# A change to a kernel

A Trainium2 kernel in raw Bass. Each change is traced through the code before it is run; then its result is given, and at the end why.

## The inputs

The reference program's inputs, by name, type and shape:

~~~text
x: float32 [8, 256, 512]
ctx_2048: float32 [8, 256, 512]
L0_attn_Wq: float32 [512, 2048]
L0_attn_Wk: float32 [512, 512]
L0_attn_Wv: float32 [512, 512]
L0_attn_Wo: float32 [2048, 512]
L0_attn_bo: float32 [512]
L0_xattn_ssm_kernel: float32 [32, 512]
L0_xattn_D: float32 [32]
L0_ffn_w_gate_up: float32 [4096, 512]
L0_ffn_w_proj: float32 [512, 2048]
~~~

## The kernel

This version passes the check below. Parts that the changes do not touch are left out, as marked.

~~~python
from contextlib import ExitStack
import concourse.bass as bass
import numpy as np
from concourse import mybir
F32 = mybir.dt.float32
F16 = mybir.dt.float16
BF16 = mybir.dt.bfloat16
I32 = mybir.dt.int32
ALU = mybir.AluOpType
ACT = mybir.ActivationFunctionType
AX_X = mybir.AxisListType.X
AX_XY = mybir.AxisListType.XY
ABSMAX = bass.bass_isa.ReduceOp.absmax
P = 128
B, S, D = 8, 256, 512
TT = S // P
DB = D // P
NH, NG, DH = 32, 8, 64
REP = NH // NG
QT, KT = NH // 2, NG // 2
KV = NG * DH
CB = NH * DH // P
CAUSAL = S + P
HM, HD = 32, 8
ND = HD // 2 + 1
WRAP = HD + ND - 1
LB = D // P
HID = 4 * D
HB = HID // P
GROUP = 64
AHEAD = 4
WQT = (2 * HID * D + D * HID) // (P * 512) // B
GUT = 2 * HID // P // B
LN_EPS = 1e-5
RMS_EPS = float(np.finfo(np.float32).eps)
ACT_SCALE = 2.0 ** 8
W_TOP = 2.0 ** 13
V_DOWN = 2.0 ** -17
SQ = 32
Q_PIECES, O_PIECES = 4, 8
CAP = 30.0
SLOPES = [float(np.float32(2.0) ** np.float32(-(h + 1) * 8.0 / NH)) for h in range(NH)]
def decoder_layer(nc, x, ctx_pairs, wq, wk, wv, wo, bo, kern, dcoef, w_gu, w_p, rope_cos, rope_sin, dist, ident, head_rows, out):
    x2_d = nc.dram_tensor("x2_scratch", (B * S, D), F32).ap()
    kpad_d = nc.dram_tensor("kernel_padded", (HM, P + D), F32).ap()
    guq_d = nc.dram_tensor("gate_up_ternary", (2 * HID, D), BF16).ap()
    pq_d = nc.dram_tensor("proj_ternary", (D, HID), BF16).ap()
# ... lines 48 to 54 left out
    with ExitStack() as stack:
        def sem(name):
            return stack.enter_context(nc.semaphore(name))
        def sb_in(where):
            return lambda name, shape, dt=F32: where.enter_context(nc.sbuf_tensor(name, shape, dt))
        sb = sb_in(stack)
        bank = stack.enter_context(nc.psum_tensor("bank", [P, 8, 512], F32))
# ... lines 62 to 67 left out
        with ExitStack() as p1:
# ... lines 69 to 71 left out
            hT_hi = sb1("hT_hi", [P, DB, S], F16)
            hT_lo = sb1("hT_lo", [P, DB, S], F16)
            xin = sb1("xin", [P, TT, D])
            wo_raw = sb1("wo_raw", [P, 2, CB // O_PIECES, D])
            ctx_hi = sb1("ctx_hi", [P, CB, S], F16)
            ctx_lo = sb1("ctx_lo", [P, CB, S], F16)
            xres = sb1("xres", [P, TT, D])
            region_o = sb1("region_o", [P, CB * D])
            qT1 = sb1("qT1", [P, QT, S])
            kz = sb1("kz", [P, KT, 2, S])
            v1 = sb1("v1", [P, TT, NG, P])
            parts = sb1("parts", [P, 2, 2, 2, S])
            region_c = sb1("region_c", [P, 3 * REP * CAUSAL])
            cos_s = sb1("cos_s", [P, S])
            sin_s = sb1("sin_s", [P, S])
            dist_s = sb1("dist_s", [P, CAUSAL])
            bo_s = sb1("bo_s", [P, D])
            head_rows_s = sb1("head_rows_s", [P, 2])
            rsum = sb1("rsum", [P, 2 * S])
            rsumT = sb1("rsumT", [P, 2 * S])
            rinv = sb1("rinv", [P, 2 * S // SQ])
# ... lines 93 to 96 left out
            wpow = sb1("wpow", [P, 4])
            winv = sb1("winv", [P, 4])
            wscale = sb1("wscale", [P, 4])
            undo_k = sb1("undo_k", [P, 2])
            undo_qk = sb1("undo_qk", [P, 2])
            undo_o = sb1("undo_o", [P, 1])
            dcol = sb1("dcol", [HM, 1])
            gsum = sb1("gsum", [P, WQT, 512 // GROUP])
# ... lines 105 to 147 left out
        sc = region_c[:].rearrange("p (n h c) -> p n h c", n=3, h=REP)
        kpad = w_bf[0:HM].rearrange("p t n -> p (t n)").bitcast(F32)[:, 0:P + D]
        wffn_parts = wffn[:].rearrange("p t n -> p (t n)").bitcast(BF16).rearrange("p (v t n) -> p v t n", v=2, t=WQT)
        w_by, w_ternary = wffn_parts[:, 0], wffn_parts[:, 1]
        I_K, I_V, I_Q, I_O = range(4)
        q_cols = [slice(c * (NH * DH // Q_PIECES), (c + 1) * (NH * DH // Q_PIECES)) for c in range(Q_PIECES)]
        o_rows = [slice(c * (CB // O_PIECES), (c + 1) * (CB // O_PIECES)) for c in range(O_PIECES)]
        k_cols, v_cols = slice(NH * DH, NH * DH + KV), slice(NH * DH + KV, NH * DH + 2 * KV)
        W_PIECES = {
# ... lines 157 to 161 left out
        FIRST = {I_K: 0, I_V: 1, I_Q: 2, I_O: 2 + Q_PIECES}
        consts_in = sem("consts_in")
        ident_in = sem("ident_in")
        rope_in = sem("rope_in")
# ... lines 166 to 171 left out
        wpiece_done = sem("wpiece_done")
        wmax_done = sem("wmax_done")
        wtop_done = sem("wtop_done")
        wscale_step = sem("wscale_step")
# ... lines 176 to 178 left out
        wo_lo_done = sem("wo_lo_done")
        undo_done = sem("undo_done")
# ... lines 181 to 187 left out
        t_filled = sem("t_filled")
# ... lines 189 to 192 left out
        q_filled = sem("q_filled")
        k_parts = sem("k_parts")
        k_summed = sem("k_summed")
        k_ready = sem("k_ready")
        v_ready = sem("v_ready")
        q_parts = sem("q_parts")
        q_ready = sem("q_ready")
        sc_filled = sem("sc_filled")
        biased = sem("biased")
        tanh_done = sem("tanh_done")
# ... lines 203 to 252 left out
        down_filled = sem("down_filled")
        y_done = sem("y_done")
        out_stored = sem("out_stored")
        N_ROPE, N_CONST = 3, 2
        QUANT_STORES = 16 * (1 + WQT - GUT)
        STEPS = NG + 2
        PREP_AT, TURN_AT = 0, 1
        WO_SCALED = O_PIECES // 2
        OUT_AT, TURN3_AT = 1, 4
        QUANT_STEPS = 11
        THRESHOLDS, DIGITS = 4, 8
        TURN = 512
        GU_TURNS = 2 * HID // TURN
        TURNS = GU_TURNS + HID // TURN
        K_BANK = 4
        def pv_bank(g):
            return 0 if g in (1, 3, 5) else 2 if g == NG - 1 else 6
        passed = sem("passed")
        def wait_apart(eng, signal, value):
            eng.wait_ge(signal, value)
            eng.sem_inc(passed, 1)
        block = stack.enter_context(nc.Block())
        @block.sync
        def _(sp):
            def load_x(b):
                sp.dma_start(xin[:], x_t[b]).then_inc(xin_in, 16)
            def load_residual(b):
                sp.dma_start(xres[:], x_t[b]).then_inc(xres_in, 16)
            def load_ffn(b):
                sp.dma_start(wffn[:, 0:GUT, :], gu_t[b]).then_inc(wffn_in, 16)
                sp.dma_start(wffn[:, GUT:WQT, :].rearrange("p a (c d) -> p (a c) d", d=S), p_t[b]).then_inc(wffn_in, 16)
            def store_ffn(b):
                sp.wait_ge(quant_step, QUANT_STEPS * (b + 1))
                sp.dma_start(guq_t[b], w_ternary[:, 0:GUT, :]).then_inc(quant_stored, 16)
                for t in range(WQT - GUT):
                    sp.dma_start(pq_t[b, :, 2 * t:2 * t + 2, :],
                                 w_ternary[:, GUT + t, :].rearrange("p (c d) -> p c d", d=S)).then_inc(quant_stored, 16)
            def store_x2(b):
                sp.wait_ge(x2_ready, TT * (b + 1))
                sp.dma_start(x2_t[b], xres[:]).then_inc(x2_stored, 16)
            def load_piece(n, dst, src):
                sp.dma_start(dst, src).then_inc(w_in[n], 16)
# ... lines 295 to 297 left out
            load_piece(FIRST[I_V], wv_raw, wv.rearrange("(k p) n -> p k n", p=P))
            sp.dma_start(cos_s[:], rope_cos).then_inc(rope_in, 16)
            sp.dma_start(sin_s[:], rope_sin).then_inc(rope_in, 16)
            sp.dma_start(head_rows_s[:], head_rows).then_inc(rope_in, 16)
            for c in range(Q_PIECES):
                load_piece(FIRST[I_Q] + c, wq_raw[:, :, q_cols[c]], wq.rearrange("(k p) n -> p k n", p=P)[:, :, q_cols[c]])
            sp.dma_start(dist_s[:], dist).then_inc(consts_in, 16)
# ... lines 305 to 307 left out
            def load_wo(c):
                sp.dma_start(wo_raw[:, c % 2], wo.rearrange("(k p) n -> p k n", p=P)[:, o_rows[c], :]).then_inc(wo_in[c % 2], 16)
            load_wo(0)
            load_wo(1)
            sp.wait_ge(t_filled, TT)
            load_x(1)
            sp.wait_ge(kpad_step, 2)
            sp.dma_start(kpad_d, kpad).then_inc(kpad_stored, 16)
            sp.wait_ge(kpad_stored, 16)
            for c in range(2, O_PIECES + 2):
                sp.wait_ge(wpiece_done, Q_PIECES + c - 1)
                load_wo(c % O_PIECES)
            load_residual(0)
            load_ffn(0)
            for c in range(2, O_PIECES):
                sp.wait_ge(wo_lo_done, c - 1)
                load_wo(c)
            def load_head(h, p):
                src = bass.AP(kpad_d.tensor, h * (P + D) + 1, [[1, P], [1, D]])
                sp.dma_start(toep[:, p, :], src).then_inc(toep_in[p], 16)
                sp.dma_start(cpair[:, p], ctx_pairs[h]).then_inc(toep_in[p], 16)
            def turn_over(b):
                store_x2(b - 1)
                sp.wait_ge(x2_stored, 16 * b)
                load_residual(b)
                store_ffn(b - 1)
                sp.wait_ge(quant_stored, QUANT_STORES * b)
                load_ffn(b)
            with sp.Fori(1, B - 1) as b:
                sp.wait_ge(t_filled, TT * (b + 1))
                load_x(b + 1)
                turn_over(b)
            def load_x2(tiles):
                rows = x2_d[tiles.start * P:tiles.stop * P]
                sp.dma_start(x2r[:, tiles, :], rows.rearrange("(n p) d -> p n d", p=P)).then_inc(x2r_in, 16)
            sp.wait_ge(v_filled, TT * B)
# ... lines 344 to 361 left out
        def _(pe):
# ... lines 363 to 402 left out
                    mm.then_inc(v_filled, 1)
            def scores(b, g, first):
                if g == 0:
                    pe.wait_ge(k_ready, 2 * (b + 1))
                if g % 2 == 0:
                    pe.wait_ge(q_ready, NG * b + g + 2)
                if g:
                    pe.wait_ge(biased, NG * b + g)
                elif not first:
                    pe.wait_ge(pv_free, (NG + 1) * b)
                for h in range(REP):
                    q = qT1[:, REP * (g // 2) + h, :]
                    pe.matmul(bank[:, 2 + h, 0:S], kz[:, g // 2, g % 2, 0:P], q, start=True, stop=True)
                    mm = pe.matmul(bank[:, 2 + h, S:CAUSAL], kz[:, g // 2, g % 2, P:S], q[:, P:S], start=True, stop=True)
                    mm.then_inc(sc_filled, 1)
            def values(b, g, last):
                pe.wait_ge(masked, NG * b + g + 1)
# ... lines 420 to 443 left out
            def attend(b, first=False, last=False):
                for step in range(STEPS):
                    if step < NG:
                        scores(b, step, first)
                    if step < TT and not first:
                        output(b - 1, step)
                    if step >= 2:
                        values(b, step - 2, last)
                    if step == NG and not last:
                        project_keys(b + 1)
                    if step == NG + 1 and not last:
                        project_queries(b + 1, range(0, 2))
                    if step == TURN_AT and not last:
                        for i in range(TT):
                            turn(b + 1, i)
                if not last:
                    project_queries(b + 1, range(2, NG))
                    project_values(b + 1)
# ... lines 462 to 572 left out
        def _(act):
            def high(b, i):
                act.wait_ge(t_filled, TT * b + i + 1)
                act.activation(hT_hi[:, :, i * P:(i + 1) * P], bank[:, i, :].rearrange("p (k s) -> p k s", k=DB),
                               ACT.Copy, scale=ACT_SCALE).then_inc(hT_hi_done, 1)
            def project(b, at=0):
                for i in range(TT):
                    act.wait_ge(v_filled, TT * b + i + 1)
                    act.activation(v1[:, i, :, 0:DH], bank[:, at + i, :].rearrange("p (g c) -> p g c", g=NG),
                                   ACT.Copy, scale=V_DOWN).then_inc(v_ready, 1)
            def high_weight(n, c):
                raw, hi, _ = W_PIECES[n][c]
                act.wait_ge(wscale_step, 4 * (n + 1))
                if n == I_O:
                    act.wait_ge(wo_in[c % 2], 16 * (O_PIECES // 2 + c // 2 + 1))
                    act.activation(raw, raw, ACT.Copy, scale=wscale[:, n:n + 1]).then_inc(wo_scaled, 1)
                    act.wait_ge(wo_scaled, c + 1)
                    act.copy(hi, raw).then_inc(w_hi_done, 1)
                else:
                    act.activation(hi, raw, ACT.Copy, scale=wscale[:, n:n + 1]).then_inc(w_hi_done, 1)
            def take_sums(b, g, first):
                for o in range(2):
                    act.wait_ge(pv_filled, 2 * (NG * b + g) + o + 1)
                    if o == 0 and (g or not first):
                        act.wait_ge(rsum_turned, NG * b + g)
                    last = act.copy(rsum[o * DH:(o + 1) * DH], bank[DH:P, pv_bank(g) + o, :])
                last.then_inc(sums_copied, 1)
            def high_ctx(b, g):
                act.wait_ge(pv_free, (NG + 1) * b + g + 2)
                act.activation(ctx_hi[:, 2 * g:2 * g + 2, :], ctx32[:, g % 2], ACT.Copy).then_inc(ctx_hi_done, 1)
            def round_share(f):
                act.wait_ge(wffn_in, 32 * (f + 1))
                act.copy(w_bf[:], wffn[:]).then_inc(w_rounded, 1)
            def spread(f, what, step):
# ... lines 607 to 609 left out
            def attend(b, first=False, last=False):
                for step in range(STEPS):
                    if step == 0 and not first:
                        round_share(b - 1)
                    if step == 1 and not first:
                        spread(b - 1, gscale, DIGITS)
                    if step >= 3:
                        take_sums(b, step - 3, first)
                    if step < NG:
                        s = sc[:, step % 3].rearrange("p h c -> p (h c)")
                        act.wait_ge(biased, NG * b + step + 1)
                        act.activation(s, s, ACT.Tanh, scale=1.0 / (DH ** 0.5 * CAP)).then_inc(tanh_done, 1)
                        act.wait_ge(tanh_done, NG * b + step + 1)
                        act.activation(s, s, ACT.Exp, scale=CAP).then_inc(exp_done, 1)
                    if step == 0 and not first:
                        spread(b - 1, gthr, THRESHOLDS)
                    if first and WO_SCALED < step <= WO_SCALED + O_PIECES // 2:
                        for c in range(2):
                            high_weight(I_O, 2 * (step - WO_SCALED - 1) + c)
                    if step >= 4:
                        high_ctx(b, step - 4)
                    if step == TURN_AT and not last:
                        for i in range(TT):
                            high(b + 1, i)
                take_sums(b, NG - 1, first)
                high_ctx(b, NG - 2)
                high_ctx(b, NG - 1)
                if not last:
                    project(b + 1)
            high_weight(I_K, 0)
            for i in range(TT):
# ... lines 641 to 643 left out
            project(0, at=2)
            for c in range(Q_PIECES):
                high_weight(I_Q, c)
            act.wait_ge(w_lo_done, FIRST[I_O])
            attend(0, first=True)
            with act.Fori(1, B - 1) as b:
                attend(b)
# ... lines 651 to 716 left out
        def _(dve):
# ... lines 718 to 724 left out
            def prepare(b):
                dve.wait_ge(xin_in, 16 * (b + 1))
                for i in range(TT):
                    statistics(xin[:, i, :], i, TT * b + i)
            def prepared(b):
                for i in range(TT):
                    standardise(xin[:, i, :], xin[:, i, :], i, b, ln_done)
# ... lines 732 to 736 left out
            def rotate(n, u, cos, sin, parts_done):
                src = bank[:, u, :].rearrange("p (t s) -> p t s", t=2)
                def table(t, rows):
                    return t[rows].unsqueeze(1).to_broadcast([rows.stop - rows.start, 2, S])
                dve.tensor_tensor(parts[:, n, 0], src, table(cos, slice(0, P)), ALU.mult)
                lower, upper = slice(0, DH), slice(DH, P)
                dve.tensor_tensor(parts[lower, n, 1], src[upper], table(sin, upper), ALU.mult)
                dve.tensor_tensor(parts[upper, n, 1], src[lower], table(sin, lower), ALU.mult).then_inc(parts_done, 1)
            def rotate_keys(b, first=False):
                if not first:
                    dve.wait_ge(q_ready, NG * b)
                for u in range(2):
                    dve.wait_ge(k_filled, 2 * b + u + 1)
                    rotate(u, K_BANK + u, cos_s, sin_s, k_parts)
            def sum_keys(b):
                for u in range(2):
                    dve.wait_ge(k_parts, 2 * b + u + 1)
                    dve.tensor_tensor(parts[:, u, 0], parts[:, u, 0], parts[:, u, 1], ALU.add).then_inc(k_summed, 1)
                for u in range(2):
                    dve.wait_ge(k_summed, 2 * b + u + 1)
                    for v in range(2):
                        last = dve.tensor_scalar(kz[:, 2 * u:2 * u + 2, v, :], parts[:, u, 0], undo_qk[:, v:v + 1], None, ALU.mult)
                    last.then_inc(k_ready, 1)
            def rotate_queries(b, units):
                for u in units:
                    dve.wait_ge(q_filled, NG * b + u + 1)
                    if u < 2:
                        dve.wait_ge(k_ready, 2 * b + u + 1)
                    else:
                        dve.wait_ge(q_ready, NG * b + u - 1)
                    rotate(u % 2, u % 2, cos_s, sin_s, q_parts)
            def bias(b, g):
                for h in range(REP):
                    dve.wait_ge(sc_filled, REP * (NG * b + g) + h + 1)
                    last = dve.scalar_tensor_tensor(sc[:, g % 3, h, :], dist_s[:], SLOPES[REP * g + h],
                                                    bank[:, 2 + h, 0:CAUSAL], ALU.mult, ALU.add)
                last.then_inc(biased, 1)
# ... lines 774 to 802 left out
            def largest_of_piece(n, c):
                if n == I_O:
                    dve.wait_ge(wo_in[c % 2], 16 * (c // 2 + 1))
                else:
                    dve.wait_ge(w_in[FIRST[n] + c], 16)
                raw = W_PIECES[n][c][0]
                if len(W_PIECES[n]) == 1:
                    dve.tensor_reduce(wmax[:, n:n + 1], raw, AX_XY, ALU.max, apply_absolute_value=True).then_inc(wmax_done, 1)
                else:
                    dve.tensor_reduce(wmax_piece[:, FIRST[n] - 2 + c:FIRST[n] - 1 + c], raw, AX_XY, ALU.max,
                                      apply_absolute_value=True).then_inc(wpiece_done, 1)
            def largest_of_pieces(n):
                first, end = FIRST[n] - 2, FIRST[n] - 2 + len(W_PIECES[n])
                dve.wait_ge(wpiece_done, end)
                dve.tensor_reduce(wmax[:, n:n + 1], wmax_piece[:, first:end], AX_X, ALU.max).then_inc(wmax_done, 1)
            def find_scale(n):
                dve.wait_ge(wtop_done, n + 1)
                one = slice(n, n + 1)
                dve.tensor_scalar(wpow[:, one].bitcast(I32), wtop[:, one].bitcast(I32), 0x7F800000, None,
                                  ALU.bitwise_and).then_inc(wscale_step, 1)
                dve.wait_ge(wscale_step, 4 * n + 1)
                dve.tensor_scalar(wpow[:, one], wpow[:, one], 2.0 ** -100, 2.0 ** 100, ALU.max, ALU.min).then_inc(wscale_step, 1)
                dve.wait_ge(wscale_step, 4 * n + 2)
                dve.reciprocal(winv[:, one], wpow[:, one]).then_inc(wscale_step, 1)
                dve.wait_ge(wscale_step, 4 * n + 3)
                dve.tensor_scalar(wscale[:, one], winv[:, one], W_TOP, None, ALU.mult).then_inc(wscale_step, 1)
            def low_weight(n, c):
                raw, hi, lo = W_PIECES[n][c]
                dve.wait_ge(w_hi_done, FIRST[n] + c + 1)
                dve.scalar_tensor_tensor(lo, raw, wscale[:, n:n + 1], hi, ALU.mult, ALU.subtract).then_inc(w_lo_done, 1)
# ... lines 833 to 842 left out
            def statistics2(n):
                step = 2 * B * TT + 2 * n
                dve.bn_stats(ln2_stats[:, n, :], x2r[:, n, :]).then_inc(ln_step, 1)
                dve.wait_ge(ln_step, step + 1)
                dve.bn_aggr(ln2_mv[:, n, :], ln2_stats[:, n, :]).then_inc(ln_step, 1)
# ... lines 848 to 877 left out
            def attend(b, first=False, last=False):
                for step in range(STEPS):
                    if step < NG:
                        bias(b, step)
                    if step == PREP_AT and not last:
                        prepare(b + 1)
                    if step == PREP_AT + 1 and not last:
                        prepared(b + 1)
                    if step == TURN_AT + 1 and not last:
                        for i in range(TT):
                            low(b + 1, i)
                    if step == 0 and not first:
                        find_thresholds(b - 1)
                        find_digits(b - 1)
                    if step == 1 and not first:
                        scale_digits(b - 1)
                    if step < TT and not first:
                        output(b - 1, step)
                    if step >= 3:
                        normalise(b, step - 3, first)
                    if step == NG and not last:
                        rotate_keys(b + 1)
                    if step == NG + 1 and not last:
                        sum_keys(b + 1)
                        rotate_queries(b + 1, range(0, 2))
                    if last and step >= STEPS - B + 1:
                        if step == STEPS - B + 1:
                            dve.wait_ge(x2r_in, 16)
                        if step == STEPS - 1:
                            dve.wait_ge(x2r_in, 32)
                        for n in range(TT):
                            statistics2(TT * (step - STEPS + B - 1) + n)
                    if first:
                        weigh_wo(step)
                normalise(b, NG - 1, first)
                if not last:
                    rotate_queries(b + 1, range(2, NG))
            def undo_scale(dst, src, n):
                dve.tensor_scalar(dst[:], src[:], wpow[:, n:n + 1], 1.0 / (ACT_SCALE * W_TOP), ALU.mult, ALU.mult).then_inc(undo_done, 1)
            prepare(0)
            largest_of_piece(I_K, 0)
            prepared(0)
# ... lines 920 to 924 left out
            find_scale(I_V)
            low_weight(I_V, 0)
            dve.wait_ge(rope_in, 16 * N_ROPE)
            undo_scale(undo_k, head_rows_s, I_K)
            for c in range(Q_PIECES):
                largest_of_piece(I_Q, c)
            largest_of_pieces(I_Q)
            rotate_keys(0, first=True)
            find_scale(I_Q)
            dve.wait_ge(undo_done, 1)
            undo_scale(undo_qk, undo_k, I_Q)
            dve.wait_ge(undo_done, 2)
            dve.memset(kpad[:, 0:P], 0.0).then_inc(kpad_step, 1)
            low_weight(I_Q, 0)
            sum_keys(0)
            for c in range(1, Q_PIECES):
                low_weight(I_Q, c)
                rotate_queries(0, range(2 * c - 2, 2 * c))
            rotate_queries(0, range(NG - 2, NG))
            dve.wait_ge(kern_in, 32)
            dve.tensor_tensor(kpad[:, P:P + 1], kpad[:, P:P + 1], dcol[:], ALU.add).then_inc(kpad_step, 1)
            dve.wait_ge(consts_in, 16 * N_CONST)
            dve.wait_ge(w_lo_done, FIRST[I_Q])
            dve.sem_inc(pv_free, 1)
            attend(0, first=True)
            with dve.Fori(1, B - 1) as b:
# ... lines 951 to 1071 left out
        def _(pool):
            def deviation(n, steps=None, mv=ln_mv, var=ln_var, rstd=ln_rstd, tiles=slice(0, TT)):
                wait_apart(pool, ln_step, 2 * TT * (n + 1) if steps is None else steps)
                v, r = var[:, tiles], rstd[:, tiles]
                pool.tensor_scalar(v, mv[:, tiles, 1], LN_EPS, None, ALU.add).then_inc(var_done, 1)
                pool.wait_ge(var_done, n + 1)
                pool.tensor_tensor(r, v, exponent[:].to_broadcast([P, tiles.stop - tiles.start]), ALU.pow).then_inc(rstd_done, 1)
            def deviation3(b):
                deviation(B + 2 + b, 2 * TT * (2 * B + b + 1))
            def add_parts(b, units):
                for u in units:
                    pool.wait_ge(q_parts, NG * b + u + 1)
                    pool.tensor_tensor(qT1[:, 2 * u:2 * u + 2, :], parts[:, u % 2, 0], parts[:, u % 2, 1], ALU.add).then_inc(q_ready, 1)
            def mask(b, g):
                wait_apart(pool, exp_done, NG * b + g + 1)
                s = sc[:, g % 3]
                for col in (0, S):
                    last = pool.affine_select(s[:, :, col:col + P], s[:, :, col:col + P], pattern=[[0, REP], [1, P]],
                                              compare_op=ALU.is_ge, fill=0.0, base=0, channel_multiplier=-1)
                last.then_inc(masked, 1)
            def low_ctx(b, g):
                pool.wait_ge(ctx_hi_done, NG * b + g + 1)
                pool.tensor_tensor(ctx_lo[:, 2 * g:2 * g + 2, :], ctx32[:, g % 2], ctx_hi[:, 2 * g:2 * g + 2, :],
                                   ALU.subtract).then_inc(ctx_lo_done, 1)
            def largest(n):
                pool.wait_ge(wmax_done, n + 1)
                pool.partition_all_reduce(wtop[:, n:n + 1], wmax[:, n:n + 1], P, ABSMAX).then_inc(wtop_done, 1)
            def attend(b, first=False, last=False):
                for step in range(STEPS):
                    if step < NG:
                        mask(b, step)
                    if step == PREP_AT and not last:
                        deviation(b + 1)
                    if step == WO_SCALED - 1 and first:
                        largest(I_O)
                    if first and WO_SCALED < step <= WO_SCALED + O_PIECES // 2:
                        for c in range(2 * (step - WO_SCALED - 1), 2 * (step - WO_SCALED)):
                            raw, hi, lo = W_PIECES[I_O][c]
                            pool.wait_ge(w_hi_done, FIRST[I_O] + c + 1)
                            pool.tensor_tensor(lo, raw, hi, ALU.subtract).then_inc(wo_lo_done, 1)
                    if step == NG + 1 and not last:
                        add_parts(b + 1, range(0, 2))
                    if step >= 4:
                        low_ctx(b, step - 4)
                for n in range(2):
                    low_ctx(b, NG - 2 + n)
                    if not last:
                        add_parts(b + 1, range(n + 2, n + 3))
                if not last:
                    add_parts(b + 1, range(4, NG))
            pool.memset(exponent[:], -0.5).then_inc(fills, 1)
            pool.memset(v1[:, :, :, DH:P], 1.0).then_inc(fills, 1)
            pool.wait_ge(fills, 1)
            deviation(0)
            for n in (I_K, I_V, I_Q):
                largest(n)
            add_parts(0, range(NG))
            attend(0, first=True)
            with pool.Fori(1, B - 1) as b:
                attend(b)
# ... lines 1132 to 1180 left out
def shape_constants():
    inv_freq = (1.0 / np.float32(10000.0) ** (np.arange(0, DH, 2, dtype=np.float32) / np.float32(DH))).astype(np.float32)
    freqs = inv_freq[:, None] * np.arange(S, dtype=np.float32)[None, :]
    cos = np.tile(np.cos(freqs).astype(np.float32), (4, 1))
    sin = np.tile(np.sin(freqs).astype(np.float32), (4, 1))
    sin[P // 2:] *= -1.0
    t, s = np.arange(P)[:, None], np.arange(S)[None, :]
    dist = np.concatenate([-np.abs(s - t), -np.abs(s[:, P:] - t - P)], axis=1).astype(np.float32)
    second = np.arange(P) // (DH // 2) % 2
    rows = np.stack([1 - second, second], axis=1).astype(np.float32)
    return cos, sin, dist, np.eye(P, dtype=np.float32), rows
def kernel(x, ctx_2048, L0_attn_Wq, L0_attn_Wk, L0_attn_Wv, L0_attn_Wo, L0_attn_bo, L0_xattn_ssm_kernel, L0_xattn_D,
           L0_ffn_w_gate_up, L0_ffn_w_proj):
    import concourse.bacc as bacc
    from concourse.bass_utils import run_bass_kernel_spmd
    def by_tiles(w, heads):
        w = np.asarray(w)
        return w.reshape(D, KT, 2, heads, DH // 2, 2).transpose(0, 1, 3, 5, 2, 4).reshape(D, -1)
    c = np.asarray(ctx_2048).reshape(B, HM, HD, LB, P).transpose(1, 4, 3, 0, 2)[:, ::-1]
    c = np.concatenate([c, c[..., 0:WRAP - HD]], axis=-1).reshape(HM, P, LB * B, WRAP)
    cos, sin, dist, ident, rows = shape_constants()
    arrays = {
        "x": x, "ctx_pairs": c, "wq": by_tiles(L0_attn_Wq, REP), "wk": by_tiles(L0_attn_Wk, 1), "wv": L0_attn_Wv, "wo": L0_attn_Wo,
        "bo": L0_attn_bo, "kern": L0_xattn_ssm_kernel, "dcoef": L0_xattn_D, "w_gu": L0_ffn_w_gate_up, "w_p": L0_ffn_w_proj,
        "rope_cos": cos, "rope_sin": sin, "dist": dist, "ident": ident, "head_rows": rows,
    }
    arrays = {n: np.ascontiguousarray(a) for n, a in arrays.items()}
    nc = bacc.Bacc("TRN2", target_bir_lowering=False, num_devices=1)
    aps = [nc.dram_tensor(n, a.shape, mybir.dt.from_np(a.dtype), kind="ExternalInput").ap() for n, a in arrays.items()]
    out = nc.dram_tensor("out", (B, S, D), F32, kind="ExternalOutput").ap()
    decoder_layer(nc, *aps, out)
    r = run_bass_kernel_spmd(nc, [arrays], core_ids=[0])
    return r.results[0]["out"]
~~~

## The check

Each version is built for the chip and then run in the instruction-level simulator with its race detector on. The run must end, and the outputs must be finite and agree with the reference within bounds. A version can fail by a data race, a semaphore race, a deadlock, NaN or inf, wrong values, a read of memory that it has not written, or a refusal by the build. The simulator fills memory that was never written with NaN and refuses most reads of bytes that still belong to an earlier tile.

## Change 1, to the kernel above

~~~diff
--- before.py
+++ after.py
@@ -35,12 +35,14 @@
 RMS_EPS = float(np.finfo(np.float32).eps)
 ACT_SCALE = 2.0 ** 8
 W_TOP = 2.0 ** 13
+QK_DOWN = 2.0 ** -16
 V_DOWN = 2.0 ** -17
 SQ = 32
 Q_PIECES, O_PIECES = 4, 8
+RING = 3
 CAP = 30.0
 SLOPES = [float(np.float32(2.0) ** np.float32(-(h + 1) * 8.0 / NH)) for h in range(NH)]
-def decoder_layer(nc, x, ctx_pairs, wq, wk, wv, wo, bo, kern, dcoef, w_gu, w_p, rope_cos, rope_sin, dist, ident, head_rows, out):
+def decoder_layer(nc, x, ctx_pairs, wq, wk, wv, wo, bo, kern, dcoef, w_gu, w_p, rope_cos, rope_sin, dist, ident, out):
     x2_d = nc.dram_tensor("x2_scratch", (B * S, D), F32).ap()
     kpad_d = nc.dram_tensor("kernel_padded", (HM, P + D), F32).ap()
     guq_d = nc.dram_tensor("gate_up_ternary", (2 * HID, D), BF16).ap()
@@ -72,21 +74,20 @@
             hT_hi = sb1("hT_hi", [P, DB, S], F16)
             hT_lo = sb1("hT_lo", [P, DB, S], F16)
             xin = sb1("xin", [P, TT, D])
-            wo_raw = sb1("wo_raw", [P, 2, CB // O_PIECES, D])
+            parts = sb1("parts", [P, RING, 2, 2, S])
+            q_lo = sb1("q_lo", [P, 2, 2, S], F16)
             ctx_hi = sb1("ctx_hi", [P, CB, S], F16)
             ctx_lo = sb1("ctx_lo", [P, CB, S], F16)
             xres = sb1("xres", [P, TT, D])
             region_o = sb1("region_o", [P, CB * D])
-            qT1 = sb1("qT1", [P, QT, S])
-            kz = sb1("kz", [P, KT, 2, S])
+            q_s = sb1("q_s", [P, 2, QT, S], F16)
+            k_s = sb1("k_s", [P, 2, 2, KT, S], F16)
             v1 = sb1("v1", [P, TT, NG, P])
-            parts = sb1("parts", [P, 2, 2, 2, S])
             region_c = sb1("region_c", [P, 3 * REP * CAUSAL])
             cos_s = sb1("cos_s", [P, S])
             sin_s = sb1("sin_s", [P, S])
             dist_s = sb1("dist_s", [P, CAUSAL])
             bo_s = sb1("bo_s", [P, D])
-            head_rows_s = sb1("head_rows_s", [P, 2])
             rsum = sb1("rsum", [P, 2 * S])
             rsumT = sb1("rsumT", [P, 2 * S])
             rinv = sb1("rinv", [P, 2 * S // SQ])
@@ -97,8 +98,8 @@
             wpow = sb1("wpow", [P, 4])
             winv = sb1("winv", [P, 4])
             wscale = sb1("wscale", [P, 4])
-            undo_k = sb1("undo_k", [P, 2])
-            undo_qk = sb1("undo_qk", [P, 2])
+            cap_scale = sb1("cap_scale", [P, 1])
+            dist_scale = sb1("dist_scale", [P, 1])
             undo_o = sb1("undo_o", [P, 1])
             dcol = sb1("dcol", [HM, 1])
             gsum = sb1("gsum", [P, WQT, 512 // GROUP])
@@ -148,6 +149,7 @@
         sc = region_c[:].rearrange("p (n h c) -> p n h c", n=3, h=REP)
         kpad = w_bf[0:HM].rearrange("p t n -> p (t n)").bitcast(F32)[:, 0:P + D]
         wffn_parts = wffn[:].rearrange("p t n -> p (t n)").bitcast(BF16).rearrange("p (v t n) -> p v t n", v=2, t=WQT)
+        wo_raw = wffn[:, 0:4].rearrange("p (v c) n -> p v c n", v=2)
         w_by, w_ternary = wffn_parts[:, 0], wffn_parts[:, 1]
         I_K, I_V, I_Q, I_O = range(4)
         q_cols = [slice(c * (NH * DH // Q_PIECES), (c + 1) * (NH * DH // Q_PIECES)) for c in range(Q_PIECES)]
@@ -193,10 +195,15 @@
         q_filled = sem("q_filled")
         k_parts = sem("k_parts")
         k_summed = sem("k_summed")
-        k_ready = sem("k_ready")
+        k_hi_done = sem("k_hi_done")
+        k_lo_done = sem("k_lo_done")
+        k_in = sem("k_in")
         v_ready = sem("v_ready")
         q_parts = sem("q_parts")
-        q_ready = sem("q_ready")
+        q_summed = sem("q_summed")
+        q_hi_done = sem("q_hi_done")
+        q_lo_done = sem("q_lo_done")
+        q_in = [sem(f"q_in{u}") for u in range(NG)]
         sc_filled = sem("sc_filled")
         biased = sem("biased")
         tanh_done = sem("tanh_done")
@@ -253,7 +260,7 @@
         down_filled = sem("down_filled")
         y_done = sem("y_done")
         out_stored = sem("out_stored")
-        N_ROPE, N_CONST = 3, 2
+        N_ROPE, N_CONST = 2, 2
         QUANT_STORES = 16 * (1 + WQT - GUT)
         STEPS = NG + 2
         PREP_AT, TURN_AT = 0, 1
@@ -298,7 +305,6 @@
             load_piece(FIRST[I_V], wv_raw, wv.rearrange("(k p) n -> p k n", p=P))
             sp.dma_start(cos_s[:], rope_cos).then_inc(rope_in, 16)
             sp.dma_start(sin_s[:], rope_sin).then_inc(rope_in, 16)
-            sp.dma_start(head_rows_s[:], head_rows).then_inc(rope_in, 16)
             for c in range(Q_PIECES):
                 load_piece(FIRST[I_Q] + c, wq_raw[:, :, q_cols[c]], wq.rearrange("(k p) n -> p k n", p=P)[:, :, q_cols[c]])
             sp.dma_start(dist_s[:], dist).then_inc(consts_in, 16)
@@ -311,17 +317,36 @@
             load_wo(1)
             sp.wait_ge(t_filled, TT)
             load_x(1)
+            def group_rows(t, v):
+                return t.rearrange("(e v p) n -> v e p n", e=2, v=2)[v]
+            def place_parts(b):
+                sp.wait_ge(k_lo_done, 2 * (b + 1))
+                for part in range(2):
+                    for v in range(2):
+                        k = k_s[:, part, v].rearrange("p t s -> p (t s)")
+                        sp.dma_start(group_rows(k, 1 - v), group_rows(k, v)).then_inc(k_in, 16)
+                for u in range(NG):
+                    sp.wait_ge(q_lo_done, NG * b + u + 1)
+                    low_part = q_lo[:, u % 2].rearrange("p t s -> p (t s)")
+                    for v in range(2):
+                        q = q_s[:, v, 2 * u:2 * u + 2].rearrange("p t s -> p (t s)")
+                        sp.dma_start(group_rows(q, 1 - v), group_rows(low_part, v)).then_inc(q_in[u], 16)
+            place_parts(0)
+            for c in range(2, O_PIECES + 2):
+                sp.wait_ge(wpiece_done, Q_PIECES + c - 1)
+                load_wo(c % O_PIECES)
             sp.wait_ge(kpad_step, 2)
             sp.dma_start(kpad_d, kpad).then_inc(kpad_stored, 16)
             sp.wait_ge(kpad_stored, 16)
-            for c in range(2, O_PIECES + 2):
-                sp.wait_ge(wpiece_done, Q_PIECES + c - 1)
-                load_wo(c % O_PIECES)
             load_residual(0)
-            load_ffn(0)
+            sp.wait_ge(t_filled, 2 * TT)
+            load_x(2)
             for c in range(2, O_PIECES):
                 sp.wait_ge(wo_lo_done, c - 1)
                 load_wo(c)
+            sp.wait_ge(wo_lo_done, O_PIECES)
+            load_ffn(0)
+            place_parts(1)
             def load_head(h, p):
                 src = bass.AP(kpad_d.tensor, h * (P + D) + 1, [[1, P], [1, D]])
                 sp.dma_start(toep[:, p, :], src).then_inc(toep_in[p], 16)
@@ -333,10 +358,13 @@
                 store_ffn(b - 1)
                 sp.wait_ge(quant_stored, QUANT_STORES * b)
                 load_ffn(b)
-            with sp.Fori(1, B - 1) as b:
-                sp.wait_ge(t_filled, TT * (b + 1))
-                load_x(b + 1)
+            with sp.Fori(1, B - 2) as b:
                 turn_over(b)
+                sp.wait_ge(t_filled, TT * (b + 2))
+                load_x(b + 2)
+                place_parts(b + 1)
+            turn_over(B - 2)
+            place_parts(B - 1)
             def load_x2(tiles):
                 rows = x2_d[tiles.start * P:tiles.stop * P]
                 sp.dma_start(x2r[:, tiles, :], rows.rearrange("(n p) d -> p n d", p=P)).then_inc(x2r_in, 16)
@@ -403,17 +431,21 @@
                     mm.then_inc(v_filled, 1)
             def scores(b, g, first):
                 if g == 0:
-                    pe.wait_ge(k_ready, 2 * (b + 1))
+                    pe.wait_ge(k_in, 64 * (b + 1))
                 if g % 2 == 0:
-                    pe.wait_ge(q_ready, NG * b + g + 2)
+                    for u in (g, g + 1):
+                        pe.wait_ge(q_in[u], 32 * (b + 1))
                 if g:
                     pe.wait_ge(biased, NG * b + g)
                 elif not first:
                     pe.wait_ge(pv_free, (NG + 1) * b)
                 for h in range(REP):
-                    q = qT1[:, REP * (g // 2) + h, :]
-                    pe.matmul(bank[:, 2 + h, 0:S], kz[:, g // 2, g % 2, 0:P], q, start=True, stop=True)
-                    mm = pe.matmul(bank[:, 2 + h, S:CAUSAL], kz[:, g // 2, g % 2, P:S], q[:, P:S], start=True, stop=True)
+                    q = q_s[:, g % 2, REP * (g // 2) + h, :]
+                    high, low = (k_s[:, part, g % 2, g // 2, :] for part in range(2))
+                    pe.matmul(bank[:, 2 + h, 0:S], high[:, 0:P], q, start=True, stop=False)
+                    pe.matmul(bank[:, 2 + h, 0:S], low[:, 0:P], q, start=False, stop=True)
+                    pe.matmul(bank[:, 2 + h, S:CAUSAL], high[:, P:S], q[:, P:S], start=True, stop=False)
+                    mm = pe.matmul(bank[:, 2 + h, S:CAUSAL], low[:, P:S], q[:, P:S], start=False, stop=True)
                     mm.then_inc(sc_filled, 1)
             def values(b, g, last):
                 pe.wait_ge(masked, NG * b + g + 1)
@@ -600,6 +632,18 @@
             def high_ctx(b, g):
                 act.wait_ge(pv_free, (NG + 1) * b + g + 2)
                 act.activation(ctx_hi[:, 2 * g:2 * g + 2, :], ctx32[:, g % 2], ACT.Copy).then_inc(ctx_hi_done, 1)
+            def high_keys(b):
+                for u in range(2):
+                    act.wait_ge(k_summed, 2 * b + u + 1)
+                    for v in range(2):
+                        last = act.copy(k_s[:, 0, v, 2 * u:2 * u + 2, :], parts[:, u, 0])
+                    last.then_inc(k_hi_done, 1)
+            def high_queries(b, units):
+                for u in units:
+                    act.wait_ge(q_summed, NG * b + u + 1)
+                    for v in range(2):
+                        last = act.copy(q_s[:, v, 2 * u:2 * u + 2, :], parts[:, (u + 2) % RING, 0])
+                    last.then_inc(q_hi_done, 1)
             def round_share(f):
                 act.wait_ge(wffn_in, 32 * (f + 1))
                 act.copy(w_bf[:], wffn[:]).then_inc(w_rounded, 1)
@@ -618,7 +662,7 @@
                     if step < NG:
                         s = sc[:, step % 3].rearrange("p h c -> p (h c)")
                         act.wait_ge(biased, NG * b + step + 1)
-                        act.activation(s, s, ACT.Tanh, scale=1.0 / (DH ** 0.5 * CAP)).then_inc(tanh_done, 1)
+                        act.activation(s, s, ACT.Tanh, scale=cap_scale[:]).then_inc(tanh_done, 1)
                         act.wait_ge(tanh_done, NG * b + step + 1)
                         act.activation(s, s, ACT.Exp, scale=CAP).then_inc(exp_done, 1)
                     if step == 0 and not first:
@@ -631,9 +675,17 @@
                     if step == TURN_AT and not last:
                         for i in range(TT):
                             high(b + 1, i)
+                if not last:
+                    high_keys(b + 1)
                 take_sums(b, NG - 1, first)
+                if not last:
+                    high_queries(b + 1, range(0, 1))
                 high_ctx(b, NG - 2)
+                if not last:
+                    high_queries(b + 1, range(1, 2))
                 high_ctx(b, NG - 1)
+                if not last:
+                    high_queries(b + 1, range(2, NG))
                 if not last:
                     project(b + 1)
             high_weight(I_K, 0)
@@ -644,6 +696,9 @@
             project(0, at=2)
             for c in range(Q_PIECES):
                 high_weight(I_Q, c)
+                if c == 1:
+                    high_keys(0)
+            high_queries(0, range(NG))
             act.wait_ge(w_lo_done, FIRST[I_O])
             attend(0, first=True)
             with act.Fori(1, B - 1) as b:
@@ -744,7 +799,7 @@
                 dve.tensor_tensor(parts[upper, n, 1], src[lower], table(sin, lower), ALU.mult).then_inc(parts_done, 1)
             def rotate_keys(b, first=False):
                 if not first:
-                    dve.wait_ge(q_ready, NG * b)
+                    dve.wait_ge(q_lo_done, NG * b)
                 for u in range(2):
                     dve.wait_ge(k_filled, 2 * b + u + 1)
                     rotate(u, K_BANK + u, cos_s, sin_s, k_parts)
@@ -752,19 +807,20 @@
                 for u in range(2):
                     dve.wait_ge(k_parts, 2 * b + u + 1)
                     dve.tensor_tensor(parts[:, u, 0], parts[:, u, 0], parts[:, u, 1], ALU.add).then_inc(k_summed, 1)
-                for u in range(2):
-                    dve.wait_ge(k_summed, 2 * b + u + 1)
-                    for v in range(2):
-                        last = dve.tensor_scalar(kz[:, 2 * u:2 * u + 2, v, :], parts[:, u, 0], undo_qk[:, v:v + 1], None, ALU.mult)
-                    last.then_inc(k_ready, 1)
+            def low_keys(b, u):
+                dve.wait_ge(k_hi_done, 2 * b + u + 1)
+                for v in range(2):
+                    last = dve.tensor_tensor(k_s[:, 1, v, 2 * u:2 * u + 2, :], parts[:, u, 0], k_s[:, 0, v, 2 * u:2 * u + 2, :],
+                                             ALU.subtract)
+                last.then_inc(k_lo_done, 1)
             def rotate_queries(b, units):
                 for u in units:
                     dve.wait_ge(q_filled, NG * b + u + 1)
-                    if u < 2:
-                        dve.wait_ge(k_ready, 2 * b + u + 1)
-                    else:
-                        dve.wait_ge(q_ready, NG * b + u - 1)
-                    rotate(u % 2, u % 2, cos_s, sin_s, q_parts)
+                    if u in (1, 2):
+                        dve.wait_ge(k_lo_done, 2 * b + u)
+                    if u >= RING:
+                        dve.wait_ge(q_lo_done, NG * b + u - RING + 1)
+                    rotate((u + 2) % RING, u % 2, cos_s, sin_s, q_parts)
             def bias(b, g):
                 for h in range(REP):
                     dve.wait_ge(sc_filled, REP * (NG * b + g) + h + 1)
@@ -821,7 +877,7 @@
                 dve.tensor_scalar(wpow[:, one].bitcast(I32), wtop[:, one].bitcast(I32), 0x7F800000, None,
                                   ALU.bitwise_and).then_inc(wscale_step, 1)
                 dve.wait_ge(wscale_step, 4 * n + 1)
-                dve.tensor_scalar(wpow[:, one], wpow[:, one], 2.0 ** -100, 2.0 ** 100, ALU.max, ALU.min).then_inc(wscale_step, 1)
+                dve.tensor_scalar(wpow[:, one], wpow[:, one], 2.0 ** -50, 2.0 ** 100, ALU.max, ALU.min).then_inc(wscale_step, 1)
                 dve.wait_ge(wscale_step, 4 * n + 2)
                 dve.reciprocal(winv[:, one], wpow[:, one]).then_inc(wscale_step, 1)
                 dve.wait_ge(wscale_step, 4 * n + 3)
@@ -899,7 +955,7 @@
                         rotate_keys(b + 1)
                     if step == NG + 1 and not last:
                         sum_keys(b + 1)
-                        rotate_queries(b + 1, range(0, 2))
+                        rotate_queries(b + 1, range(0, 1))
                     if last and step >= STEPS - B + 1:
                         if step == STEPS - B + 1:
                             dve.wait_ge(x2r_in, 16)
@@ -909,11 +965,13 @@
                             statistics2(TT * (step - STEPS + B - 1) + n)
                     if first:
                         weigh_wo(step)
+                if not last:
+                    for u in range(2):
+                        low_keys(b + 1, u)
+                    rotate_queries(b + 1, range(1, 2))
                 normalise(b, NG - 1, first)
                 if not last:
                     rotate_queries(b + 1, range(2, NG))
-            def undo_scale(dst, src, n):
-                dve.tensor_scalar(dst[:], src[:], wpow[:, n:n + 1], 1.0 / (ACT_SCALE * W_TOP), ALU.mult, ALU.mult).then_inc(undo_done, 1)
             prepare(0)
             largest_of_piece(I_K, 0)
             prepared(0)
@@ -925,25 +983,34 @@
             find_scale(I_V)
             low_weight(I_V, 0)
             dve.wait_ge(rope_in, 16 * N_ROPE)
-            undo_scale(undo_k, head_rows_s, I_K)
             for c in range(Q_PIECES):
                 largest_of_piece(I_Q, c)
             largest_of_pieces(I_Q)
             rotate_keys(0, first=True)
             find_scale(I_Q)
-            dve.wait_ge(undo_done, 1)
-            undo_scale(undo_qk, undo_k, I_Q)
-            dve.wait_ge(undo_done, 2)
+            by = 1.0 / (QK_DOWN * ACT_SCALE * W_TOP) ** 2
+            dve.tensor_scalar(cap_scale[:], wpow[:, I_K:I_K + 1], wpow[:, I_Q:I_Q + 1], by / (DH ** 0.5 * CAP),
+                              ALU.mult, ALU.mult)
+            dve.tensor_scalar(dist_scale[:], winv[:, I_K:I_K + 1], winv[:, I_Q:I_Q + 1], 1.0 / by, ALU.mult, ALU.mult
+                              ).then_inc(undo_done, 1)
             dve.memset(kpad[:, 0:P], 0.0).then_inc(kpad_step, 1)
             low_weight(I_Q, 0)
             sum_keys(0)
-            for c in range(1, Q_PIECES):
+            low_weight(I_Q, 1)
+            rotate_queries(0, range(0, 1))
+            for u in range(2):
+                low_keys(0, u)
+            rotate_queries(0, range(1, 2))
+            for c in range(2, Q_PIECES):
                 low_weight(I_Q, c)
                 rotate_queries(0, range(2 * c - 2, 2 * c))
             rotate_queries(0, range(NG - 2, NG))
             dve.wait_ge(kern_in, 32)
             dve.tensor_tensor(kpad[:, P:P + 1], kpad[:, P:P + 1], dcol[:], ALU.add).then_inc(kpad_step, 1)
             dve.wait_ge(consts_in, 16 * N_CONST)
+            dve.wait_ge(undo_done, 1)
+            dve.tensor_scalar(dist_s[:], dist_s[:], dist_scale[:], None, ALU.mult).then_inc(undo_done, 1)
+            dve.wait_ge(undo_done, 2)
             dve.wait_ge(w_lo_done, FIRST[I_Q])
             dve.sem_inc(pv_free, 1)
             attend(0, first=True)
@@ -1078,10 +1145,18 @@
                 pool.tensor_tensor(r, v, exponent[:].to_broadcast([P, tiles.stop - tiles.start]), ALU.pow).then_inc(rstd_done, 1)
             def deviation3(b):
                 deviation(B + 2 + b, 2 * TT * (2 * B + b + 1))
-            def add_parts(b, units):
-                for u in units:
-                    pool.wait_ge(q_parts, NG * b + u + 1)
-                    pool.tensor_tensor(qT1[:, 2 * u:2 * u + 2, :], parts[:, u % 2, 0], parts[:, u % 2, 1], ALU.add).then_inc(q_ready, 1)
+            def add_parts(b, u):
+                n = (u + 2) % RING
+                pool.wait_ge(q_parts, NG * b + u + 1)
+                pool.tensor_tensor(parts[:, n, 0], parts[:, n, 0], parts[:, n, 1], ALU.add).then_inc(q_summed, 1)
+            def low_queries(b, u, first=False):
+                pool.wait_ge(q_hi_done, NG * b + u + 1)
+                if u >= 2:
+                    pool.wait_ge(q_in[u - 2], 32 * (b + 1))
+                elif not first:
+                    pool.wait_ge(q_in[NG - 2 + u], 32 * b)
+                pool.tensor_tensor(q_lo[:, u % 2], parts[:, (u + 2) % RING, 0], q_s[:, 0, 2 * u:2 * u + 2, :],
+                                   ALU.subtract).then_inc(q_lo_done, 1)
             def mask(b, g):
                 wait_apart(pool, exp_done, NG * b + g + 1)
                 s = sc[:, g % 3]
@@ -1110,22 +1185,29 @@
                             pool.wait_ge(w_hi_done, FIRST[I_O] + c + 1)
                             pool.tensor_tensor(lo, raw, hi, ALU.subtract).then_inc(wo_lo_done, 1)
                     if step == NG + 1 and not last:
-                        add_parts(b + 1, range(0, 2))
+                        add_parts(b + 1, 0)
                     if step >= 4:
                         low_ctx(b, step - 4)
-                for n in range(2):
-                    low_ctx(b, NG - 2 + n)
+                for u in range(NG):
+                    if u < 2:
+                        low_ctx(b, NG - 2 + u)
                     if not last:
-                        add_parts(b + 1, range(n + 2, n + 3))
+                        if u:
+                            add_parts(b + 1, u)
+                            low_queries(b + 1, u - 1)
                 if not last:
-                    add_parts(b + 1, range(4, NG))
+                    low_queries(b + 1, NG - 1)
             pool.memset(exponent[:], -0.5).then_inc(fills, 1)
             pool.memset(v1[:, :, :, DH:P], 1.0).then_inc(fills, 1)
             pool.wait_ge(fills, 1)
             deviation(0)
             for n in (I_K, I_V, I_Q):
                 largest(n)
-            add_parts(0, range(NG))
+            for u in range(NG):
+                add_parts(0, u)
+                if u:
+                    low_queries(0, u - 1, first=True)
+            low_queries(0, NG - 1)
             attend(0, first=True)
             with pool.Fori(1, B - 1) as b:
                 attend(b)
@@ -1181,14 +1263,12 @@
 def shape_constants():
     inv_freq = (1.0 / np.float32(10000.0) ** (np.arange(0, DH, 2, dtype=np.float32) / np.float32(DH))).astype(np.float32)
     freqs = inv_freq[:, None] * np.arange(S, dtype=np.float32)[None, :]
-    cos = np.tile(np.cos(freqs).astype(np.float32), (4, 1))
-    sin = np.tile(np.sin(freqs).astype(np.float32), (4, 1))
+    cos = np.tile(np.cos(freqs).astype(np.float32), (4, 1)) * np.float32(QK_DOWN)
+    sin = np.tile(np.sin(freqs).astype(np.float32), (4, 1)) * np.float32(QK_DOWN)
     sin[P // 2:] *= -1.0
     t, s = np.arange(P)[:, None], np.arange(S)[None, :]
     dist = np.concatenate([-np.abs(s - t), -np.abs(s[:, P:] - t - P)], axis=1).astype(np.float32)
-    second = np.arange(P) // (DH // 2) % 2
-    rows = np.stack([1 - second, second], axis=1).astype(np.float32)
-    return cos, sin, dist, np.eye(P, dtype=np.float32), rows
+    return cos, sin, dist, np.eye(P, dtype=np.float32)
 def kernel(x, ctx_2048, L0_attn_Wq, L0_attn_Wk, L0_attn_Wv, L0_attn_Wo, L0_attn_bo, L0_xattn_ssm_kernel, L0_xattn_D,
            L0_ffn_w_gate_up, L0_ffn_w_proj):
     import concourse.bacc as bacc
@@ -1198,11 +1278,11 @@
         return w.reshape(D, KT, 2, heads, DH // 2, 2).transpose(0, 1, 3, 5, 2, 4).reshape(D, -1)
     c = np.asarray(ctx_2048).reshape(B, HM, HD, LB, P).transpose(1, 4, 3, 0, 2)[:, ::-1]
     c = np.concatenate([c, c[..., 0:WRAP - HD]], axis=-1).reshape(HM, P, LB * B, WRAP)
-    cos, sin, dist, ident, rows = shape_constants()
+    cos, sin, dist, ident = shape_constants()
     arrays = {
         "x": x, "ctx_pairs": c, "wq": by_tiles(L0_attn_Wq, REP), "wk": by_tiles(L0_attn_Wk, 1), "wv": L0_attn_Wv, "wo": L0_attn_Wo,
         "bo": L0_attn_bo, "kern": L0_xattn_ssm_kernel, "dcoef": L0_xattn_D, "w_gu": L0_ffn_w_gate_up, "w_p": L0_ffn_w_proj,
-        "rope_cos": cos, "rope_sin": sin, "dist": dist, "ident": ident, "head_rows": rows,
+        "rope_cos": cos, "rope_sin": sin, "dist": dist, "ident": ident,
     }
     arrays = {n: np.ascontiguousarray(a) for n, a in arrays.items()}
     nc = bacc.Bacc("TRN2", target_bir_lowering=False, num_devices=1)
~~~

### Trace

1. Diff, in order.
   - Constants: `QK_DOWN`, `RING = 3`; `head_rows` argument dropped.
   - Buffers: `wo_raw`, `qT1`, `kz`, `head_rows_s`, `undo_k`, `undo_qk` go. `parts` gains a third slot. `q_lo`, `q_s`, `k_s` (fp16), `cap_scale`, `dist_scale` come. `wo_raw` becomes a view of `wffn[:, 0:4]`.
   - Semaphores: `k_ready`, `q_ready` go; `k_hi_done`, `k_lo_done`, `k_in`, `q_summed`, `q_hi_done`, `q_lo_done`, `q_in[0..7]` come. `N_ROPE` is 2.
   - SP: `place_parts`, later `load_ffn(0)`, x loads one batch earlier.
   - PE `scores`: four fp16 matmuls per head.
   - ACT: `high_keys`, `high_queries`, Tanh scale from `cap_scale`.
   - DVE: `low_keys`, three-slot rotation, new scales, scaled `dist_s`, clamp at 2^-50.
   - Pool: `add_parts` in place, `low_queries`, a new tail of `attend`.
   - Host: cos and sin times 2^-16.

2. Space and views. Removed per partition: `wo_raw` 8192, `qT1` 16384, `kz` 8192, `parts` 8192, together 40960 bytes plus small ones. Added: `parts` 12288, `q_lo` 2048, `q_s` 16384, `k_s` 8192, together 38912. The total shrinks. WQT = 48/8 = 6, so `wffn[:, 0:4]` exists and splits into 2 x 2 x 512, as `load_wo` needs. `load_ffn(0)` overwrites it only after `wo_lo_done` reaches 8, when the last reader of raw, the pool subtraction, is done. Closed.

3. Arithmetic. Projected q is true q times 2^8 · 2^13/wpow, then 2^-16, so 2^5/wpow. The score carries 2^10/(wpow_k · wpow_q). `by` is 2^-10, `cap_scale` multiplies by wpow_k · wpow_q · by, and `dist_scale` by the inverse. These agree. Does fp16 overflow? With a normalised row of norm at most about 22.6 and weights below 2·wpow, |q|/wpow is at most about 1024, about 1448 after rotation, and times 32 about 46300, under 65504. The two score ranges 0:256 and 256:384 share a bank; the first group has issued all its matmuls before the second start, so the clearing of bits that the Trainium skill describes on the PSUM page breaks no open sum.

4. Rotation slots. Keys use 0 and 1; query u uses (u+2)%3: 2, 0, 1, 2, 0, 1, 2, 0. u = 1 waits `k_lo_done` 2b+1, u = 2 waits 2b+2, u = 3 waits `q_lo_done` 8b+1, which frees slot 2, and u = 7 waits 8b+5, which frees the slot of u = 4. The next keys wait `q_lo_done` 8b. No slot is overwritten early. `q_lo` slot u%2 is guarded by `q_in[u - 2]`, or by `q_in[NG - 2 + u]` at 32b across batches.

5. `cap_scale` has no increment of its own. ACT reads it after `biased`, a later DVE instruction; the DVE queue is strict FIFO by the PSUM page of the Trainium skill, and `dist_scale` behind it signals `undo_done`, awaited before `dist_s` is scaled. Closed.

6. `group_rows` DMAs. The pattern on SBUF is e with step 64 partitions and count 2, p with step 1 partition and count 32, then n. The Trainium skill on DMA says that a non-leading dim stepping whole partitions builds and runs but mis-addresses on the chip. Whether the simulator follows the chip or the flat reading cannot be told from these lines. It stays a possible fault; as written flat, rows of group 1-v receive rows of group v, which is what `scores` wants.

7. Prologue order. DVE: `sum_keys(0)`, `low_weight(I_Q, 1)`, rotate 0, `low_keys`. ACT: high weights 0 and 1, `high_keys(0)`, weights 2 and 3, `high_queries(0, ...)`. Pool: `add_parts(0,0)`, `add_parts(0,1)`, `low_queries(0,0)`, and so on. DVE u = 3 needs `q_lo_done` 1, which needs `q_parts` 2 and `q_hi_done` 1; both are already in reach. Pool `low_queries(0,2)` needs `q_in[0]` 32; SP is in `place_parts(0)` by then. The prologue proceeds; `q_summed` ends at 8.

8. SP in the middle. `load_x(2)` waits `t_filled` 4, met at PE step 1 of `attend(0)`. Loop b = 1..5 loads x 3..7; then `turn_over(6)` and `place_parts(7)`. The counts close.

9. Tail of `attend(0)`, the three compute queues. ACT, after its last step: `high_keys(1)`, `take_sums(0,7)`, `high_queries(1, 0)`, `high_ctx(0,6)`, `high_queries(1, range(1, 2))`, `high_ctx(0,7)`, then the rest.
   Pool at step 9: `add_parts(b + 1, 0)`, giving `q_summed` 9; `low_ctx(0,5)`. Then `for u in range(NG)`. At u = 0: `low_ctx(0,6)`, which waits `ctx_hi_done` 7. At u = 1: first `low_ctx(0,7)`, then `add_parts(1,1)`, then `low_queries(1,0)`.

10. Can pool and ACT wait on each other here? `low_ctx(0,6)`: ACT reaches `high_ctx(0,6)` after `high_queries(1,0)`, which needs `q_summed` 9. Met, so `ctx_hi_done` becomes 7 and pool goes on.
    Next, pool's `low_ctx(0,7)` runs `pool.wait_ge(ctx_hi_done, NG * b + g + 1)`, value 8. The eighth increment is `high_ctx(0,7)`. On ACT that stands behind `high_queries(1,1)`, whose wait is `act.wait_ge(q_summed, NG * b + u + 1)` with b = 1, u = 1, value 10. The tenth increment is `add_parts(1,1)`, the only printed incrementer being `add_parts`. On pool it stands behind `low_ctx(0,7)`.
    ACT waits for 10 with `q_summed` at 9; pool waits for 8 with `ctx_hi_done` at 7.

11. Does anything else break the cycle? DVE's rotate 1 raises `q_parts`, not `q_summed`. The prologue gave exactly 8 sums. The waits of `high_ctx(0,7)` on `pv_free` come after the blocked instruction. Both queues are in order, so neither blocked wait can be passed. SP is then held in `place_parts(1)`, since `q_lo_done` stays at 8, and PE at `scores(1,0)`. The cycle does not depend on timing.

12. Weighing. The mutual wait of ACT and pool at the end of `attend(0)` is certain on every schedule. The partition-stepping DMA of step 6 runs earlier, but its effect in the simulator is uncertain, and a wrong result would not be compared before the run ends. The slots, the space and the scales close. The forecast is that the run hangs in the first batch's tail, on `ctx_hi_done` against `q_summed`.

Verdict before the run: it deadlocks (chance of passing: 3 in 100).

### Result

The version was refused by the build.

~~~text
AssertionError: Cannot rearrange SBTensorHandle or PSumTensorHandle across different partitions
  line 282, in decoder_layer: @block.sync
  line 334, in _: place_parts(0)
  line 327, in place_parts: sp.dma_start(group_rows(k, 1 - v), group_rows(k, v)).then_inc(k_in, 16)
  line 321, in group_rows: return t.rearrange("(e v p) n -> v e p n", e=2, v=2)[v]
~~~

## Trying a fix

The build stops in `place_parts(0)`: `group_rows` calls `t.rearrange("(e v p) n -> v e p n", e=2, v=2)`, which splits the 128 partitions of an SBUF view over several dims. Rows 32v to 32v+31 and 64+32v to 64+32v+31 cannot be one access pattern, because partitions come from dim 0 only. Step 6 named this pattern but took the build to accept it. A repair needs one plain partition slice per `e`, so twice the DMAs: `k_in` gains 128 a batch and each `q_in` 64, and every wait must follow. The refusal also hides the mutual wait of step 10: pool's `low_ctx(0,7)` stands before `add_parts(1,1)`, which ACT needs before `high_ctx(0,7)`. Moving `add_parts` ahead of that `low_ctx` mends it and keeps the order on ACT.

~~~diff
--- before.py
+++ after.py
@@ -318,6 +318,7 @@
             sp.wait_ge(t_filled, TT)
             load_x(1)
-            def group_rows(t, v):
-                return t.rearrange("(e v p) n -> v e p n", e=2, v=2)[v]
+            def group_rows(t, e, v):
+                start = e * DH + v * (DH // 2)
+                return t[start:start + DH // 2]
             def place_parts(b):
                 sp.wait_ge(k_lo_done, 2 * (b + 1))
@@ -325,5 +326,6 @@
                     for v in range(2):
                         k = k_s[:, part, v].rearrange("p t s -> p (t s)")
-                        sp.dma_start(group_rows(k, 1 - v), group_rows(k, v)).then_inc(k_in, 16)
+                        for e in range(2):
+                            sp.dma_start(group_rows(k, e, 1 - v), group_rows(k, e, v)).then_inc(k_in, 16)
                 for u in range(NG):
                     sp.wait_ge(q_lo_done, NG * b + u + 1)
@@ -331,5 +333,6 @@
                     for v in range(2):
                         q = q_s[:, v, 2 * u:2 * u + 2].rearrange("p t s -> p (t s)")
-                        sp.dma_start(group_rows(q, 1 - v), group_rows(low_part, v)).then_inc(q_in[u], 16)
+                        for e in range(2):
+                            sp.dma_start(group_rows(q, e, 1 - v), group_rows(low_part, e, v)).then_inc(q_in[u], 16)
             place_parts(0)
             for c in range(2, O_PIECES + 2):
@@ -432,8 +435,8 @@
             def scores(b, g, first):
                 if g == 0:
-                    pe.wait_ge(k_in, 64 * (b + 1))
+                    pe.wait_ge(k_in, 128 * (b + 1))
                 if g % 2 == 0:
                     for u in (g, g + 1):
-                        pe.wait_ge(q_in[u], 32 * (b + 1))
+                        pe.wait_ge(q_in[u], 64 * (b + 1))
                 if g:
                     pe.wait_ge(biased, NG * b + g)
@@ -1153,7 +1156,7 @@
                 pool.wait_ge(q_hi_done, NG * b + u + 1)
                 if u >= 2:
-                    pool.wait_ge(q_in[u - 2], 32 * (b + 1))
+                    pool.wait_ge(q_in[u - 2], 64 * (b + 1))
                 elif not first:
-                    pool.wait_ge(q_in[NG - 2 + u], 32 * b)
+                    pool.wait_ge(q_in[NG - 2 + u], 64 * b)
                 pool.tensor_tensor(q_lo[:, u % 2], parts[:, (u + 2) % RING, 0], q_s[:, 0, 2 * u:2 * u + 2, :],
                                    ALU.subtract).then_inc(q_lo_done, 1)
@@ -1190,10 +1193,10 @@
                         low_ctx(b, step - 4)
                 for u in range(NG):
+                    if u and not last:
+                        add_parts(b + 1, u)
                     if u < 2:
                         low_ctx(b, NG - 2 + u)
-                    if not last:
-                        if u:
-                            add_parts(b + 1, u)
-                            low_queries(b + 1, u - 1)
+                    if u and not last:
+                        low_queries(b + 1, u - 1)
                 if not last:
                     low_queries(b + 1, NG - 1)
~~~

Each DMA now names 32 consecutive partitions on both sides, and 8 key and 4 query DMAs match waits of 128 and 64. In the tail, `q_parts` 10 comes before `normalise(b, 7)` on DVE, so pool's second sum needs nothing from `high_ctx(b, 7)`; ACT and pool then both proceed. No space is added. Remaining risks are a race or a missed wait on left-out lines, and the fp16 range; the printed orders close. Chance of passing: 77 in 100.

The patched version passed the check.

The run confirms that plain 32-partition slices build, that the doubled counts fit, and that the tail ends; the patched version was not run on a chip. The patch cures both faults, though no run tested the reordered pool loop alone. The only order it adds puts `low_ctx(b, NG - 1)` behind `add_parts(b + 1, 1)`. It gives up single DMAs for pairs and keeps the fp16 split whole.

## Why change 1 failed

The deciding rule is the message's: a rearrange may not split the partition dim of a view of an `SBTensorHandle` or `PSumTensorHandle`. Step 6 cites the related chip rule, that a non-leading dim of an SBUF-side DMA pattern that steps whole partitions mis-addresses. Before the change no printed DMA moved rows between head groups: `kz` was masked by row through `undo_qk`.

The second rule: two in-order queues hang when each waits for an increment that stands behind the other's wait. Before the change ACT's tail waited for no query sum.

On a chip. The build refuses this version, so no program exists and nothing reaches a chip.

The trace in hindsight. Step 6 had the right line and left it open. It derived `e` with step 64 partitions and `p` with step 1, cited the page's warning, then said that the effect could not be told and that the pattern "as written flat" does what `scores` wants. It assumed that the rearrange would build. The printed code showed what set it apart: `k_s[:, part, v].rearrange("p t s -> p (t s)")` and its like keep `p` whole, while `group_rows` splits and reorders the partition dim of an SBUF view. Step 12 then set this aside as running earlier with uncertain effect, though a refused pattern comes before any run.

Steps 9 and 10 found a second fault, which the refusal kept from running, and the printed lines bear that mutual wait out. Step 11's place for PE, `scores(1,0)`, is not supported. DVE stops at the rotation of query unit 3, which waits for `q_lo_done` 9. PE must first finish `project_queries(b + 1, range(2, NG))`, whose units `rotate` reads from only two banks (`u % 2`), so PE probably stops there. In the patched version `add_parts(b + 1, u)` for u = 1 runs between the two late `low_ctx` calls, which is early enough.

To carry over. When a change adds a `rearrange` of an SBUF or PSUM view, for a DMA or for any other instruction, check that the partitions stay one whole leading dim in the pattern, and settle that before tracing any semaphores.
